# A change to a kernel

A Trainium2 kernel in raw Bass. Each change is traced through the code before it is run; then its result is given, and at the end why.

## The inputs

From the reference program:

~~~python
kernel_name = 'mk_gnn_preln_d1_gnn_r32_da4fb7'
~~~

The reference program's inputs, by name, type and shape:

~~~text
x: float32 [50000, 160]
src: int32 [50000]
dst: int32 [50000]
edge_attr_32: float32 [50000, 32]
node_vec1: float32 [50000, 1]
L0_gnn_W1: float32 [64, 8, 64]
L0_gnn_W2: float32 [32, 8, 64]
L0_gnn_W3: float32 [64, 8, 32]
L0_gnn_W4: float32 [32, 8, 32]
L0_gnn_Wm: float32 [160, 160]
L0_gnn_bm: float32 [160]
L0_gnn_Wu: float32 [320, 160]
L0_gnn_bu: float32 [160]
~~~

## The kernel

This version passes the check below. Parts that the changes do not touch are left out, as marked.

~~~python
import concourse.bass as bass
from concourse import mybir
from contextlib import ExitStack
F32 = mybir.dt.float32
BF16 = mybir.dt.bfloat16
I32 = mybir.dt.int32
ALU = mybir.AluOpType
ACT = mybir.ActivationFunctionType
N = 50000
S0, V0 = 64, 32
D = S0 + 3 * V0
EB = 8
DE = EB + 3 * EB
EPS = 1e-5
P = 128
G = 4
T = -(-N // (P * G)) * G
NB = T // G
NPAD = P * T
# ... lines 20 to 44 stand in the diff
        self.slot = u % RING
        self.par = u % 2
        self.turn = i * (UNROLL // RING) + u // RING
def after(k, n):
# ... lines 49 to 64 stand in the diff
        def sb(name, shape, dt):
            return ctx.enter_context(nc.sbuf_tensor(name, shape, dt))
        def sem(name):
            return ctx.enter_context(nc.semaphore(name))
        h_dram = nc.dram_tensor("h_dram", (NPAD, D), F32, kind="Internal").ap()
        et_dram = nc.dram_tensor("et_dram", (NB * 3 * DE, W), BF16, kind="Internal").ap()
        ident = sb("ident", [P, P], F32)
# ... lines 72 to 81 stand in the diff
        wma = sb("wma", [P, D], F32)
        wmb = sb("wmb", [P, D], F32)
        wmta = sb("wmta", [P, 2, P], F32)
        wmtb = sb("wmtb", [P, 2, P], F32)
        wub = sb("wub", [P, 2, D], F32)
        wfa = sb("wfa", [P, D], F32)
        wfb = sb("wfb", [P, D], F32)
        wta = sb("wta", [P, D], F32)
        wtb = sb("wtb", [P, D], F32)
        perm_a = sb("perm_a", [P, D], F32)
        perm_b = sb("perm_b", [V0, D], F32)
        src_i = sb("src_i", [P, NB, G], I32)
        dst_i = sb("dst_i", [P, NB, G], I32)
        part_i = sb("part_i", [P, 2, NB, G], I32)
        src_f = sb("src_f", [P, NB, 2, G], F32)
        src_b = sb("src_b", [P, NB, 2, G], BF16)
        prod = sb("prod", [P, 2, PRODUCTS, W], F32)
        prod_flat = prod[:, :, :, :].rearrange("p a b c -> p (a b c)")
# ... lines 100 to 106 stand in the diff
        er_s = sb("er_s", [P, 2, G, DE], F32)
        et_w = sb("et_w", [3 * DE, RING, W], BF16)
# ... lines 109 to 112 left out
        eps = sb("eps", [P, 1], F32)
        hta = sb("hta", [P, 2, W], F32)
        htb = sb("htb", [P, 2, W], F32)
# ... lines 116 to 121 stand in the diff
        count = sb("count", [P, G], F32)
        shift = sb("shift", [P, G], F32)
        row_f = sb("row_f", [P, 2, G], F32)
        m_s = sb("m_s", [P, G, D], F32)
        dd_s = sb("dd_s", [P, 2, G, D], F32)
        dst_slot = sb("dst_slot", [P, 2, G], I32)
        srcf_slot = sb("srcf_slot", [P, 2, 2, G], F32)
# ... lines 129 to 142 stand in the diff
        s_passed = sem("pool_waits_passed")
        s_passed_v = sem("vector_waits_passed")
# ... lines 145 to 151 left out
        s_h = sem("node_relu")
        s_ht_ps = sem("node_transposed")
        s_ht = sem("node_transposed_copied")
        s_base_ps = sem("node_product")
        s_base = sem("node_base")
        s_split = sem("edge_split_chain")
        s_ep = sem("edge_split")
        s_et_ps = sem("edge_transposed")
        s_et = sem("edge_transposed_copied")
# ... lines 161 to 165 left out
        s_mslot = sem("src_slots_ready")
        s_gath = [sem(f"h_gathered{q}") for q in range(2)]
# ... lines 168 to 173 stand in the diff
        s_md = sem("messages_in_psum")
        s_mdc = sem("messages_copied")
# ... lines 176 to 179 left out
        def rows(ap, p0, p1, width, g):
            return ap.rearrange("(p t) c -> p (t c)", t=T)[p0:p1, bass.ds(g * (G * width), G * width)]
        x_head = x[0:(P - 1) * T, :]
        e_head = e[0:(P - 1) * T, :]
        def tail_rows(ap, width, g):
            return ap[(P - 1) * T:N, :].rearrange("(p t) c -> p (t c)", p=1)[:, bass.ds(g * (G * width), G * width)]
        N_WLOAD = [0]
# ... lines 187 to 200 stand in the diff
                    sp.dma_start(d[0:SPLIT, :], rows(head, 0, SPLIT, width, g)).then_inc(s[q], 16)
                    sp.dma_start(d[SPLIT:P - 1, :], rows(head, SPLIT, P - 1, width, g)).then_inc(s[q], 16)
                    if full:
                        sp.dma_start(d[P - 1:P, :], tail_rows(whole, width, g)).then_inc(s[q], 16)
                    else:
                        sp.sem_inc(s[q], 16)
            def store(g, q):
                sp.wait_ge(s_h, g + 1)
                sp.dma_start(rows(h_dram, 0, P, D, g), h_s[:, q].rearrange("p g c -> p (g c)")).then_inc(s_hst[q], 16)
                sp.wait_ge(s_et, g + 1)
                sp.dma_start(et_dram[bass.ds(g * (3 * DE), 3 * DE), :], et_w[:, q, :]).then_inc(s_est[q], 16)
                sp.wait_ge(s_base, g + 1)
                sp.dma_start(rows(out, 0, P, D, g), base_s[:, q].rearrange("p g c -> p (g c)")).then_inc(s_bst[q], 16)
            AHEAD = RING - 1
# ... lines 215 to 223 stand in the diff
                    node_block(i * RING + (q + 1), (q + 1) % RING, True)
            for g in range(43, 50):
                node_block(g, g % RING, g + AHEAD < B_FULL)
            with sp.Fori(7, 13) as i:
                for q in range(RING):
                    node_block(i * RING + (q + 1), (q + 1) % RING, False)
            for g in range(NB - AHEAD, NB):
                store(g, g % RING)
            for q in range(RING):
# ... lines 233 to 245 stand in the diff
            pool.memset(ident_b[:, :], 0.0).then_inc(s_const, 1)
            pool.memset(pick[:, :], 0.0).then_inc(s_const, 1)
            pool.memset(sum_b[:, :], 0.0).then_inc(s_const, 1)
            pool.memset(upto[:, :], 1.0).then_inc(s_const, 1)
            pool.iota(dump_row[:, :], [[0, 1]], base=DUMP, channel_multiplier=1,
                      allow_small_or_imprecise_dtypes=True).then_inc(s_const, 1)
            pool.wait_ge(s_const, 6)
            for m in (ident, ident_b):
                pool.affine_select(out=m[:, :], in_=m[:, :], compare_op=ALU.not_equal, fill=1.0, base=0,
                                   pattern=[[-1, P]], channel_multiplier=1).then_inc(s_const, 1)
            pool.affine_select(out=upto[:, :], in_=upto[:, :], compare_op=ALU.is_ge, fill=0.0, base=0,
                               pattern=[[-1, P]], channel_multiplier=1).then_inc(s_const, 1)
            for n in range(3):
                pool.affine_select(out=pick[:, :], in_=pick[:, :], compare_op=ALU.not_equal, fill=1.0, base=-DE * n,
                                   pattern=[[-1, DE]], channel_multiplier=1).then_inc(s_const, 1)
                pool.wait_ge(s_const, 10 + n)
            for n in range(4):
                pool.affine_select(out=sum_b[:, :], in_=sum_b[:, :], compare_op=ALU.not_equal, fill=1.0, base=-V0 * n,
                                   pattern=[[-1, V0]], channel_multiplier=1).then_inc(s_const, 1)
                pool.wait_ge(s_const, 13 + n)
            def wait(s, value):
                pool.wait_ge(s, value)
                pool.sem_inc(s_passed, 1)
            def split(b):
# ... lines 270 to 272 left out
                wait(s_e[b.slot], (b.turn + 1) * 48)
                if after(b.g, 2):
                    wait(s_et_ps, b.g - 1)
                part, rest, e_in = ep_s[:, b.par], er_s[:, b.par], e_s[:, b.slot]
                link(pool.tensor_copy(part[:, :, 0, :], e_in), 1)
                link(pool.tensor_tensor(rest, e_in, part[:, :, 0, :], ALU.subtract), 2)
# ... lines 279 to 285 stand in the diff
                    in_offset=bass.IndirectOffsetOnAxis(ap=dst_slot[:, q, t:t + 1], axis=0),
                ).then_inc(s_gath[q], 16)
            def scatter(k, q, t):
                if t in (0, 2):
                    wait(s_mdc, k * 4 + 3 + t // 2)
                if after(k, 1) or t > 0:
# ... lines 292 to 296 left out
            for q in range(RING):
                pool.wait_ge(s_hst[q], 16 * (NB // RING))
# ... lines 299 to 302 left out
            for q in range(RING):
                pool.wait_ge(s_bst[q], 16 * (NB // RING))
            def edge_block(k, q, with_gather=True):
                if with_gather:
                    wait(s_aux, k * AUX + 2)
                    wait(s_dslot, k + 3)
                if after(k, 2):
                    wait(s_rows, k - 1)
                for t in range(G):
                    if with_gather:
                        gather(k + 2, q, t)
                    if after(k, 2):
                        scatter(k - 2, q, t)
            for k in range(4):
                edge_block(k, k % 2)
            with pool.Fori(2, NB // 2 - 1) as i:
                for q in range(2):
                    edge_block(i * 2 + q, q)
            for k in range(NB - 2, NB + 2):
                edge_block(k, k % 2, with_gather=False)
# ... lines 323 to 357 stand in the diff
                    act.wait_ge(s_rstd, b.g - 1)
                nc.scalar.activation(std[:, b.par, :], mv[:, b.par, :, 1], ACT.Sqrt, bias=eps[:, 0:1],
                                     scale=1.0).then_inc(s_std, 1)
            def relu(b):
                act.wait_ge(s_z, b.g + 1)
                if after(b.g, RING):
                    act.wait_ge(s_hst[b.slot], b.turn * 16)
                nc.scalar.activation(h_s[:, b.slot, :, 0:S0], z_s[:, b.par, :, 0:S0], ACT.Relu)
                nc.scalar.activation(h_s[:, b.slot, :, S0:D].rearrange("p g (i c) -> p g i c", i=3),
                                     z_s[:, b.par, :, S0:D].rearrange("p g (c i) -> p g i c", i=3),
                                     ACT.Relu).then_inc(s_h, 1)
            def copy_transposed(b):
                act.wait_ge(s_ht_ps, b.g + 1)
                if after(b.g, 2):
                    act.wait_ge(s_base_ps, b.g - 1)
                nc.scalar.activation(hta[:, b.par, :], ps[:, b.par, :], ACT.Copy)
                nc.scalar.activation(htb[0:V0, b.par, :], ps[0:V0, 2, :], ACT.Copy).then_inc(s_ht, 1)
                act.wait_ge(s_et_ps, b.g + 1)
# ... lines 376 to 383 stand in the diff
            def slot_src(k, q):
                nc.scalar.activation(srcf_slot[:, q].rearrange("p a g -> p (a g)"),
# ... lines 386 to 406 stand in the diff
                    act.wait_ge(s_scat, (k - 1) * (G * 16))
                j = n % 2
                dest = m_s[:, 2 * j:2 * j + 2, :] if n < 2 else dd_s[:, q, 2 * j:2 * j + 2, :]
                nc.scalar.activation(dest, ps[:, 7, 0:2 * D].rearrange("p (a b) -> p a b", a=2), ACT.Copy).then_inc(s_mdc, 1)
            def copy_tp(k):
                act.wait_ge(s_contr, k + 1)
                if after(k, 1):
                    act.wait_ge(s_md, (k - 1) * 4 + 2)
# ... lines 415 to 421 stand in the diff
                    copy_tp(k - 1)
                if nxt:
                    if prev:
                        act.wait_ge(s_same, k)
                    slot_src(k + 1, o)
# ... lines 427 to 508 stand in the diff
                    last = v.bn_stats(out=stats[:, b.par, t, :], in_=x_s[:, b.slot, t, :])
# ... lines 510 to 512 left out
                for t in range(G):
                    last = v.bn_aggr(out=mv[:, b.par, t, :], in_=stats[:, b.par, t, :])
                last.then_inc(s_var, 1)
            def normalise(b):
                dve.wait_ge(s_std, b.g + 1)
                v.reciprocal(rstd[:, b.par, :], std[:, b.par, :]).then_inc(s_rstd, 1)
                dve.wait_ge(s_rstd, b.g + 1)
                if after(b.g, 2):
                    dve.wait_ge(s_h, b.g - 1)
# ... lines 522 to 525 left out
            def add_base(b):
                dve.wait_ge(s_base_ps, b.g + 1)
                if after(b.g, RING):
                    dve.wait_ge(s_bst[b.slot], b.turn * 16)
                for j in range(2):
                    last = v.tensor_tensor(base_s[:, b.slot, 2 * j:2 * j + 2, :],
# ... lines 532 to 553 stand in the diff
                                    pair, ALU.mult)
                    last = v.tensor_tensor(prod[:, q, f + 2:f + 4, :], op[:, Y3:Y3 + 2, :], pair, ALU.mult)
                last.then_inc(s_prod, 1)
            def owners(k, q):
                dve.wait_ge(s_rep, k * STEPS + OWNERS + 1)
                dve.wait_ge(s_mslot, k + 1)
# ... lines 560 to 566 stand in the diff
                dve.wait_ge(s_prod, k * STEPS + OWNERS + 1)
                v.scalar_tensor_tensor(out=shift[:, :], in0=count[:, :], scalar=1.5, in1=srcf_slot[:, q, 1, :],
                                       op0=ALU.is_gt, op1=ALU.mult).then_inc(s_shift, 1)
                dve.wait_ge(s_shift, k + 1)
                v.tensor_tensor(row_f[:, q, :], shift[:, :], srcf_slot[:, q, 0, :], ALU.add).then_inc(s_same, 1)
            def row_numbers(k, q):
                dve.wait_ge(s_same, k + 1)
# ... lines 574 to 598 stand in the diff
            last.then_inc(s_wt_ps, 1)
            pe.wait_ge(s_wt_sb, 1)
            for n in range(2):
                mm(ps[:, 2 + n, 0:D], wmta[:, n, :], wub[:, 0, :], start=True, stop=False)
# ... lines 603 to 637 stand in the diff
                if n == 0:
                    pe.wait_ge(s_gath[q], (c + 1) * (G * 16))
                    for t in range(G):
                        r = nc.tensor.transpose(ps[:, 6, P * t:P * (t + 1)], hg[:, q, t, 0:P], ident[:, :])
                elif n == 1:
# ... lines 643 to 649 stand in the diff
                    pe.wait_ge(s_etl[q], (c + 1) * 16)
                if u == OWNERS:
# ... lines 652 to 686 stand in the diff
                if u == EV2:
                    for j in range(2):
                        for i3 in range(3):
                            last = mm(tp_v[i3], sum_b[:, :], pr[:, FIRST[EV0 + i3] + 2 + j, :], start=False, stop=(j == 1))
                    last.then_inc(s_contr, 1)
            def messages(k, q, n):
                if n == 0:
                    pe.wait_ge(s_tp, k + 1)
                if n > 0 or after(k, 1):
                    pe.wait_ge(s_mdc, k * 4 + n)
                for t in (2 * (n % 2), 2 * (n % 2) + 1):
                    o = ps[:, 7, D * (t % 2):D * (t % 2 + 1)]
                    if n < 2:
                        mm(o, tpa[:, P * t:P * (t + 1)], wfa[:, :], start=True, stop=False)
                        last = mm(o, tpb[:, P * t:P * (t + 1)], wfb[:, :], start=False, stop=True)
# ... lines 702 to 721 stand in the diff
            edge_block(1, 1, 0)
            with pe.Fori(1, NB // 2 - 1) as i:
                for q in range(2):
                    edge_block(i * 2 + q, q, i)
# ... lines 726 to 731 stand in the diff
        "L0_gnn_bm", "L0_gnn_Wu", "L0_gnn_bu"]
# ... lines 733 to 746 left out
~~~

## The check

Each version is built for the chip and then run in the instruction-level simulator with its race detector on. The run must end, and the outputs must be finite and agree with the reference within bounds. A version can fail by a data race, a semaphore race, a deadlock, NaN or inf, wrong values, a read of memory that it has not written, or a refusal by the build. The simulator fills memory that was never written with NaN and refuses most reads of bytes that still belong to an earlier tile.

## Change 1, to the kernel above

~~~diff
--- before.py
+++ after.py
@@ -20,25 +20,24 @@
 TAIL = N - (P - 1) * T
 B_FULL = TAIL // G
 SPLIT = 112
-W = G * P
-DUMP = N
-assert TAIL % G == 0 and NPAD >= N + P
 RING = 7
 UNROLL = 2 * RING
 assert NB % UNROLL == 0
-STEPS = 7
-ES_A, ES_B, ES_C, OWNERS, EV0, EV1, EV2 = range(STEPS)
-REPS = {ES_A: (0, 1), ES_B: (2, 4), ES_C: (3, 5), EV0: (6, 7), EV1: (8, 9), EV2: (10, 11)}
-CHUNKS = {ES_A: 2, ES_B: 4, ES_C: 4, OWNERS: 0, EV0: 4, EV1: 4, EV2: 4}
+STEPS = 6
+ES0, ES1, OWNERS, EV0, EV1, EV2 = range(STEPS)
+REPS = {ES0: (0,), ES1: (1,), EV0: (2, 3), EV1: (4, 5), EV2: (6, 7)}
+CHUNKS = {ES0: 5, ES1: 5, OWNERS: 0, EV0: 4, EV1: 4, EV2: 4}
 FIRST = [sum(CHUNKS[v] for v in range(u)) for u in range(STEPS)]
 PRODUCTS = sum(CHUNKS.values())
-XS, XV, Y3 = 0, 1, 4
-OPERANDS = 6
-AUX_STEP = {0: 0, 4: 1, 5: 2, 6: 3}
-MD_STEP = {2: 0, 4: 1, 5: 2, 6: 3}
+XS, XV, Y3 = 0, 2, 5
+OPERANDS = 7
+BY_DMA = ((XS, 0), (XS + 1, V0), (XV, S0))
+AUX_STEP = {0: 0, 3: 1, 4: 2, 5: 3}
 AUX = 4
-def nothing(b):
-    pass
+MD_STEP = {1: (2, 3), 3: (1, 0), 4: (1, 1), 5: (1, 2)}
+W = G * P
+DUMP = N
+assert TAIL % G == 0 and NPAD >= N + P and S0 == 2 * V0 and P == 4 * V0
 class At:
     def __init__(self, i, u):
         self.g = i * UNROLL + u
@@ -49,16 +48,17 @@
     return not isinstance(k, int) or k >= n
 def pass_over_nodes(engine, *stages):
     for u in range(UNROLL):
-        for j, stage in enumerate(stages[:u + 1]):
-            stage(At(0, u - j))
+        for stage, lag in stages:
+            if u >= lag:
+                stage(At(0, u - lag))
     with engine.Fori(1, NB // UNROLL) as i:
         for u in range(UNROLL):
-            for j, stage in enumerate(stages):
-                stage(At(i, u - j))
-    for u in range(len(stages) - 1):
-        for j, stage in enumerate(stages):
-            if j > u:
-                stage(At(NB // UNROLL - 1, UNROLL + u - j))
+            for stage, lag in stages:
+                stage(At(i, u - lag))
+    for u in range(max(lag for _, lag in stages)):
+        for stage, lag in stages:
+            if u < lag:
+                stage(At(NB // UNROLL - 1, UNROLL + u - lag))
 def tp_message_passing(nc, x, src, dst, e, w1, w2, w3, w4, wm, bm, wu, bu, out):
     ctx = ExitStack()
     with ctx:
@@ -72,10 +72,10 @@
         ident_b = sb("ident_b", [P, P], BF16)
         upto = sb("upto", [P, P], F32)
         pick = sb("pick", [3 * DE, DE], BF16)
-        rep = sb("rep", [3 * DE, 12, P], BF16)
+        rep = sb("rep", [3 * DE, 8, P], BF16)
         sum_b = sb("sum_b", [P, V0], F32)
         dump_row = sb("dump_row", [P, 1], F32)
-        w1c = sb("w1c", [P, 4, S0], F32)
+        w1c = sb("w1c", [P, 2, 2, S0], F32)
         w2c = sb("w2c", [P, 2, S0], F32)
         w4c = sb("w4c", [P, 2, V0], F32)
         w3c = sb("w3c", [P, 2, P], F32)
@@ -100,7 +100,7 @@
         ring_cols = RING * G * D
         x_s, h_s = (prod_flat[:, n * ring_cols:(n + 1) * ring_cols].rearrange("p (r g d) -> p r g d", r=RING, g=G)
                     for n in range(2))
-        z_s = sb("z_s", [P, 2, G, D], F32)
+        z_s = prod_flat[:, 2 * ring_cols:2 * ring_cols + 2 * G * D].rearrange("p (q g d) -> p q g d", q=2, g=G)
         base_s = sb("base_s", [P, RING, G, D], F32)
         e_s = sb("e_s", [P, RING, G, DE], F32)
         ep_s = sb("ep_s", [P, 2, G, 3, DE], BF16)
@@ -116,6 +116,7 @@
         et = sb("et", [3 * DE, 2, W], BF16)
         hg = sb("hg", [P, 2, G, D], F32)
         operand = sb("operand", [P, 2, OPERANDS, W], F32)
+        ht_raw = sb("ht_raw", [P, W], F32)
         tpa = sb("tpa", [P, W], F32)
         tpb = sb("tpb", [P, W], F32)
         same = sb("same", [P, 2, G, P], F32)
@@ -129,14 +130,19 @@
         srcb_slot = sb("srcb_slot", [P, 2, 2, G], BF16)
         row_slot = sb("row_slot", [P, 2, G], I32)
         ps = ctx.enter_context(nc.psum_tensor("ps", [P, 8, W], F32))
-        def pair_of(q, u):
-            n = 2 * ((q * STEPS + u) % 2)
+        def pair_of(u):
+            n = 2 * (u % 2)
             return ps[:, n:n + 2, :]
         n_et = ps[0:3 * DE, 7, 0:W // 2].bitcast(BF16)
+        s_wuload = sem("node_weights_loaded")
         s_wload = sem("weights_loaded")
         s_iload = sem("indices_loaded")
         s_const = sem("pool_constants")
+        s_zero = sem("weights_zeroed")
+        s_pad = sem("indices_padded")
         s_prep = sem("vector_prep")
+        s_wt = sem("node_weights_ready")
+        s_scaled = sem("tensor_product_weights_ready")
         s_wt_ps = sem("weights_transposed")
         s_wt_sb = sem("weights_copied")
         s_tables = sem("tables_ready")
@@ -168,6 +174,7 @@
         s_rep = sem("edge_replicated")
         s_prod = sem("products_ready")
         s_contr = sem("products_contracted")
+        s_oper = [sem(f"operands_replicated{q}") for q in range(2)]
         s_aux = sem("aux_in_psum")
         s_auxc = sem("aux_copied")
         s_tp = sem("tensor_product_copied")
@@ -187,14 +194,6 @@
         block = ctx.enter_context(nc.Block())
         @block.sync
         def _(sp):
-            for table, flat in ((src_i, src), (dst_i, dst)):
-                if table is src_i:
-                    sp.wait_ge(s_prep, 2)
-                v = table[:, :, :].rearrange("p b g -> p (b g)")
-                head = flat[0:(P - 1) * T].rearrange("(p t) -> p t", t=T)
-                sp.dma_start(v[0:SPLIT, :], head[0:SPLIT, :]).then_inc(s_iload, 16)
-                sp.dma_start(v[SPLIT:P - 1, :], head[SPLIT:P - 1, :]).then_inc(s_iload, 16)
-                sp.dma_start(v[P - 1:P, 0:TAIL], flat[(P - 1) * T:N].rearrange("(p t) -> p t", p=1)).then_inc(s_iload, 16)
             def load(g, q, full):
                 for dst_t, head, whole, width, s in ((x_s, x_head, x, D, s_x), (e_s, e_head, e, DE, s_e)):
                     d = dst_t[:, q].rearrange("p g c -> p (g c)")
@@ -215,9 +214,16 @@
             def node_block(g, q, full):
                 load(g + AHEAD, (q + AHEAD) % RING, full)
                 store(g, q)
-            sp.wait_ge(s_prep, 4)
             for g in range(AHEAD):
                 load(g, g, True)
+            for table, flat in ((src_i, src), (dst_i, dst)):
+                if table is src_i:
+                    sp.wait_ge(s_pad, 1)
+                v = table[:, :, :].rearrange("p b g -> p (b g)")
+                head = flat[0:(P - 1) * T].rearrange("(p t) -> p t", t=T)
+                sp.dma_start(v[0:SPLIT, :], head[0:SPLIT, :]).then_inc(s_iload, 16)
+                sp.dma_start(v[SPLIT:P - 1, :], head[SPLIT:P - 1, :]).then_inc(s_iload, 16)
+                sp.dma_start(v[P - 1:P, 0:TAIL], flat[(P - 1) * T:N].rearrange("(p t) -> p t", p=1)).then_inc(s_iload, 16)
             node_block(0, 0, True)
             with sp.Fori(0, 6) as i:
                 for q in range(RING):
@@ -233,13 +239,22 @@
                 sp.wait_ge(s_est[q], 16 * (NB // RING))
             def load_et(k, q):
                 sp.dma_start(et[:, q, :], et_dram[bass.ds(k * (3 * DE), 3 * DE), :]).then_inc(s_etl[q], 16)
+            def replicate_operands(k, q):
+                sp.wait_ge(s_auxc, k * AUX + 1)
+                for slot, row in BY_DMA:
+                    for r in range(4):
+                        sp.dma_start(operand[V0 * r:V0 * (r + 1), q, slot, :],
+                                     ht_raw[row:row + V0, :]).then_inc(s_oper[q], 16)
             load_et(0, 0)
             load_et(1, 1)
+            replicate_operands(0, 0)
+            replicate_operands(1, 1)
             with sp.Fori(1, NB // 2) as i:
                 for q in range(2):
                     k = i * 2 + q
                     sp.wait_ge(s_rep, (k - 2) * STEPS + STEPS)
                     load_et(k, q)
+                    replicate_operands(k, q)
         @block.gpsimd
         def _(pool):
             pool.memset(ident[:, :], 0.0).then_inc(s_const, 1)
@@ -279,7 +294,7 @@
                 link(pool.tensor_copy(part[:, :, 1, :], rest), 3)
                 link(pool.tensor_tensor(rest, rest, part[:, :, 1, :], ALU.subtract), 4)
                 pool.tensor_copy(part[:, :, 2, :], rest).then_inc(s_ep, 1)
-            pass_over_nodes(pool, split)
+            pass_over_nodes(pool, (split, 0))
             def gather(k, q, t):
                 pool.indirect_dma_start(
                     out=hg[:, q, t, :], out_offset=None, in_=h_dram,
@@ -323,35 +338,32 @@
             pool.wait_ge(s_scat, NB * G * 16)
         @block.scalar
         def _(act):
-            def ld(dst_ap, src_ap):
-                act.dma_start(dst_ap, src_ap).then_inc(s_wload, 16)
-                N_WLOAD[0] += 16
-            act.wait_ge(s_prep, 1)
-            for b in range(EB):
-                ld(w1c[S0 * (b % 2):S0 * (b % 2 + 1), b // 2, :], w1[:, b, :])
-                ld(w2c[V0 * (b % 4):V0 * (b % 4 + 1), b // 4, :], w2[:, b, :])
-                ld(w4c[V0 * (b % 4):V0 * (b % 4 + 1), b // 4, :], w4[:, b, :])
+            def ld(dst_ap, src_ap, s=s_wload):
+                act.dma_start(dst_ap, src_ap).then_inc(s, 16)
+                if s is s_wload:
+                    N_WLOAD[0] += 16
+            def in_order(dst_a, dst_b, mat, s=s_wload):
+                vec = mat[S0:D, :].rearrange("(c i) n -> c i n", i=3)
+                ld(dst_a[0:S0, :], mat[0:S0, :], s)
+                ld(dst_a[S0:S0 + V0, :], vec[:, 0, :], s)
+                ld(dst_a[S0 + V0:P, :], vec[:, 1, :], s)
+                ld(dst_b[0:V0, :], vec[:, 2, :], s)
+            act.wait_ge(s_zero, 1)
+            in_order(wta, wtb, wu[0:D, :], s_wuload)
+            ld(wtb[V0:V0 + 1, :], bu.rearrange("(o n) -> o n", o=1), s_wuload)
+            act.wait_ge(s_zero, 2)
+            for r in range(4):
+                rows_r = slice(V0 * r, V0 * (r + 1))
+                for j in range(2):
+                    ld(w1c[rows_r, j, :, :], w1[:, 4 * j + r, :].rearrange("(h a) c -> a h c", h=2))
+                ld(w2c[rows_r, :, :], w2.rearrange("a (j r) c -> r a j c", r=4)[r])
+                ld(w4c[rows_r, :, :], w4.rearrange("a (j r) c -> r a j c", r=4)[r])
             ld(w3c[0:S0, :, :], w3.rearrange("a (j b) c -> a j (b c)", j=2))
-            def in_order(dst_a, dst_b, mat):
-                vec = mat[S0:D, :].rearrange("(c i) n -> c i n", i=3)
-                ld(dst_a[0:S0, :], mat[0:S0, :])
-                ld(dst_a[S0:S0 + V0, :], vec[:, 0, :])
-                ld(dst_a[S0 + V0:P, :], vec[:, 1, :])
-                ld(dst_b[0:V0, :], vec[:, 2, :])
             in_order(wma, wmb, wm)
             ld(wmb[V0:V0 + 1, :], bm.rearrange("(o n) -> o n", o=1))
             ld(wmb[S0:P, :], wm[0:S0, :])
-            in_order(wta, wtb, wu[0:D, :])
-            ld(wtb[V0:V0 + 1, :], bu.rearrange("(o n) -> o n", o=1))
             ld(wub[:, 0, :], wu[D:D + P, :])
             ld(wub[0:D - P, 1, :], wu[D + P:2 * D, :])
-            act.wait_ge(s_wt_ps, 1)
-            nc.scalar.activation(wmta[:, :, :], ps[:, 0, 0:2 * P].rearrange("p (a b) -> p a b", a=2), ACT.Copy)
-            nc.scalar.activation(wmtb[0:V0, :, :], ps[0:V0, 1, 0:2 * P].rearrange("p (a b) -> p a b", a=2),
-                                 ACT.Copy).then_inc(s_wt_sb, 1)
-            act.wait_ge(s_wt_ps, 2)
-            nc.scalar.activation(wfa[:, :], ps[:, 2, 0:D], ACT.Copy)
-            nc.scalar.activation(wfb[:, :], ps[:, 3, 0:D], ACT.Copy).then_inc(s_wt_sb, 1)
             def deviation(b):
                 act.wait_ge(s_var, b.g + 1)
                 if after(b.g, 2):
@@ -376,8 +388,16 @@
                 if after(b.g, RING):
                     act.wait_ge(s_est[b.slot], b.turn * 16)
                 nc.scalar.activation(et_w[:, b.slot, :], n_et, ACT.Copy).then_inc(s_et, 1)
-            pass_over_nodes(act, deviation, relu, copy_transposed)
+            pass_over_nodes(act, (copy_transposed, 2), (deviation, 0), (relu, 1))
+            act.wait_ge(s_wt_ps, 1)
+            nc.scalar.activation(wmta[:, :, :], ps[:, 0, 0:2 * P].rearrange("p (a b) -> p a b", a=2), ACT.Copy)
+            nc.scalar.activation(wmtb[0:V0, :, :], ps[0:V0, 1, 0:2 * P].rearrange("p (a b) -> p a b", a=2),
+                                 ACT.Copy).then_inc(s_wt_sb, 1)
+            act.wait_ge(s_wt_ps, 2)
+            nc.scalar.activation(wfa[:, :], ps[:, 2, 0:D], ACT.Copy)
+            nc.scalar.activation(wfb[:, :], ps[:, 3, 0:D], ACT.Copy).then_inc(s_wt_sb, 1)
             act.wait_ge(s_tables, 1)
+            act.wait_ge(s_iload, 96)
             def slot_dst(k, q):
                 nc.scalar.activation(dst_slot[:, q, :], dst_i[:, bass.ds(k, 1), :].rearrange("p b g -> p (b g)"),
                                      ACT.Copy).then_inc(s_dslot, 1)
@@ -386,21 +406,23 @@
                                      src_f[:, bass.ds(k, 1)].rearrange("p b a g -> p (b a g)"), ACT.Copy)
                 nc.scalar.activation(srcb_slot[:, q].rearrange("p a g -> p (a g)"),
                                      src_b[:, bass.ds(k, 1)].rearrange("p b a g -> p (b a g)"), ACT.Copy).then_inc(s_mslot, 1)
-            def copy_aux(k, q, n):
+            def copy_aux(k, q, n, turn):
                 act.wait_ge(s_aux, k * AUX + n + 1)
                 if n == 0:
-                    for r in range(2):
-                        last = nc.scalar.activation(operand[S0 * r:S0 * (r + 1), q, XS, :], ps[0:S0, 6, :], ACT.Copy)
-                    for i3 in range(2):
-                        for r in range(4):
-                            last = nc.scalar.activation(operand[V0 * r:V0 * (r + 1), q, XV + i3, :],
-                                                        ps[S0 + V0 * i3:S0 + V0 * (i3 + 1), 6, :], ACT.Copy)
+                    if after(k, 1):
+                        act.wait_ge(s_oper[1 - q], (turn + 1) * (4 * len(BY_DMA) * 16))
+                    if after(k, 2):
+                        act.wait_ge(s_prod, (k - 1) * STEPS)
+                    nc.scalar.activation(ht_raw[:, :], ps[:, 6, :], ACT.Copy).then_inc(s_auxc, 1)
+                    act.wait_ge(s_auxc, k * AUX + 1)
+                    for r in range(4):
+                        nc.scalar.activation(operand[V0 * r:V0 * (r + 1), q, XV + 1, :], ht_raw[S0 + V0:P, :], ACT.Copy)
                 elif n == 1:
                     for r in range(4):
                         last = nc.scalar.activation(operand[V0 * r:V0 * (r + 1), q, XV + 2, :], ps[0:V0, 6, :], ACT.Copy)
+                    last.then_inc(s_auxc, 1)
                 else:
-                    last = nc.scalar.activation(operand[:, q, Y3 + n - 2, :], ps[:, 6, :], ACT.Copy)
-                last.then_inc(s_auxc, 1)
+                    nc.scalar.activation(operand[:, q, Y3 + n - 2, :], ps[:, 6, :], ACT.Copy).then_inc(s_auxc, 1)
             def copy_md(k, q, n):
                 act.wait_ge(s_md, k * 4 + n + 1)
                 if n == 2 and after(k, 2):
@@ -415,7 +437,7 @@
                 nc.scalar.activation(tpa[:, :], ps[:, 4, :], ACT.Copy)
                 nc.scalar.activation(tpb[0:V0, :], ps[0:V0, 5, :], ACT.Copy)
                 nc.scalar.activation(tpb[S0:P, :], ps[S0:P, 5, :], ACT.Copy).then_inc(s_tp, 1)
-            def edge_block(k, q, nxt=True, nxt2=True):
+            def edge_block(k, q, c, nxt=True, nxt2=True):
                 o = 1 - q
                 prev = after(k, 1)
                 if prev:
@@ -427,82 +449,67 @@
                 if nxt2:
                     act.wait_ge(s_aux, k * AUX + 2)
                     slot_dst(k + 2, q)
-                if nxt and prev:
-                    act.wait_ge(s_prod, k * STEPS)
-                for n in range(4):
-                    if nxt:
-                        copy_aux(k + 1, o, n)
+                if nxt:
+                    copy_aux(k + 1, o, 0, c)
+                if after(k, 2):
+                    copy_md(k - 2, q, 3)
+                for n in range(3):
                     if prev:
                         copy_md(k - 1, o, n)
+                    if nxt:
+                        copy_aux(k + 1, o, n + 1, c)
             slot_dst(0, 0)
             slot_dst(1, 1)
             slot_src(0, 0)
             for n in range(AUX):
-                copy_aux(0, 0, n)
-            for k in range(4):
-                edge_block(k, k % 2)
-            with act.Fori(2, NB // 2 - 1) as i:
+                copy_aux(0, 0, n, None)
+            edge_block(0, 0, 0)
+            edge_block(1, 1, 0)
+            with act.Fori(1, NB // 2 - 1) as i:
                 for q in range(2):
-                    edge_block(i * 2 + q, q)
-            edge_block(NB - 2, 0, nxt2=False)
-            edge_block(NB - 1, 1, nxt=False, nxt2=False)
+                    edge_block(i * 2 + q, q, i)
+            edge_block(NB - 2, 0, NB // 2 - 1, nxt2=False)
+            edge_block(NB - 1, 1, NB // 2 - 1, nxt=False, nxt2=False)
             copy_tp(NB - 1)
+            copy_md(NB - 2, 0, 3)
             for n in range(4):
                 copy_md(NB - 1, 1, n)
         @block.vector
         def _(dve):
             v = nc.vector
-            for m in (w3c[:, :, :], wmb[:, :], wub[:, :, :], wtb[:, :], wmtb[:, :, :]):
+            v.memset(wtb[:, :], 0.0).then_inc(s_zero, 1)
+            for m in (w3c[:, :, :], wmb[:, :], wub[:, :, :], wmtb[:, :, :]):
                 last = v.memset(m, 0.0)
+            last.then_inc(s_zero, 1)
+            for m, value in ((htb[:, :, :], 0.0), (tpb[:, :], 0.0), (perm_a[:, :], 0.0), (perm_b[:, :], 0.0),
+                             (eps[:, :], EPS), (dst_i[:, :, :], 0)):
+                last = v.memset(m, value)
             last.then_inc(s_prep, 1)
-            v.memset(dst_i[:, :, :], 0)
-            v.memset(eps[:, :], EPS)
-            v.memset(tpb[:, :], 0.0)
             dve.wait_ge(s_const, 6)
             v.tensor_scalar(src_i[:, :, :].rearrange("p b g -> p (b g)"),
-                            dump_row[:, 0:1].to_broadcast([P, T]), 0.0, None, ALU.add).then_inc(s_prep, 1)
-            v.memset(htb[:, :, :], 0.0).then_inc(s_prep, 1)
-            v.memset(x_s[:, :, :, :], 0.0)
-            v.memset(e_s[:, :, :, :], 0.0).then_inc(s_prep, 1)
-            dve.wait_ge(s_prep, 4)
+                            dump_row[:, 0:1].to_broadcast([P, T]), 0.0, None, ALU.add).then_inc(s_pad, 1)
+            dve.wait_ge(s_prep, 1)
             v.memset(tpb[V0:V0 + 1, :], 1.0)
-            v.memset(htb[V0:V0 + 1, :, :], 1.0).then_inc(s_prep, 1)
-            dve.wait_ge(s_const, 12)
-            for r in range(12):
-                if r < 4:
-                    cols, n = pick[:, 2 * r:2 * r + 2], S0
-                elif r < 6:
-                    cols, n = pick[:, 4 * (r - 4):4 * (r - 4) + 4], V0
-                else:
-                    i3, j = (r - 6) // 2, (r - 6) % 2
-                    cols, n = pick[:, EB:DE].rearrange("k (b i) -> k i b", i=3)[:, i3, 4 * j:4 * j + 4], V0
-                v.tensor_copy(rep[:, r, :].rearrange("k (b a) -> k b a", a=n),
-                              cols[:, :, None].to_broadcast([3 * DE, P // n, n]))
-            dve.wait_ge(s_wload, N_WLOAD[0])
-            half = 0.5 ** 0.5
-            for m, scale in ((w1c, (S0 * EB) ** -0.5 * half), (w2c, (3.0 * V0 * EB) ** -0.5 * half),
-                             (w4c, (V0 * EB) ** -0.5 * half), (w3c, (S0 * EB) ** -0.5 * half)):
-                v.tensor_scalar(m[:, :, :], m[:, :, :], scale, None, ALU.mult)
-            v.memset(perm_a[:, :], 0.0)
-            v.memset(perm_b[:, :], 0.0).then_inc(s_prep, 1)
-            dve.wait_ge(s_prep, 6)
+            v.memset(htb[V0:V0 + 1, :, :], 1.0)
             dve.wait_ge(s_const, 9)
             v.tensor_copy(perm_a[0:S0, 0:S0], ident[0:S0, 0:S0])
-            for i3, (m, r0) in enumerate(((perm_a, S0), (perm_a, S0 + V0), (perm_b, 0))):
+            for m, r0, i3 in ((perm_a, S0, 0), (perm_a, S0 + V0, 1), (perm_b, 0, 2)):
                 last = v.tensor_copy(m[r0:r0 + V0, S0:D].rearrange("r (c i) -> r i c", i=3)[:, i3, :],
                                      ident[r0:r0 + V0, r0:r0 + V0])
             last.then_inc(s_prep, 1)
-            dve.wait_ge(s_prep, 7)
+            dve.wait_ge(s_prep, 2)
+            dve.wait_ge(s_wuload, 80)
             v.tensor_tensor(wta[:, :], wta[:, :], perm_a[:, :], ALU.add)
-            v.tensor_tensor(wtb[0:V0, :], wtb[0:V0, :], perm_b[:, :], ALU.add).then_inc(s_prep, 1)
-            dve.wait_ge(s_iload, 96)
-            v.tensor_copy(src_f[:, :, 0, :], src_i[:, :, :])
-            v.tensor_scalar(part_i[:, 0], src_i[:, :, :], 8, 8, ALU.logical_shift_right, ALU.logical_shift_left)
-            v.tensor_scalar(part_i[:, 1], src_i[:, :, :], 255, None, ALU.bitwise_and).then_inc(s_prep, 1)
-            dve.wait_ge(s_prep, 9)
-            v.tensor_scalar(src_f[:, :, 1, :], src_f[:, :, 0, :], -1.0, dump_row[:, 0:1], ALU.mult, ALU.add)
-            v.tensor_copy(src_b[:, :, 0, :], part_i[:, 0])
-            v.tensor_copy(src_b[:, :, 1, :], part_i[:, 1]).then_inc(s_tables, 1)
+            v.tensor_tensor(wtb[0:V0, :], wtb[0:V0, :], perm_b[:, :], ALU.add).then_inc(s_wt, 1)
+            dve.wait_ge(s_const, 12)
+            for r in range(8):
+                if r < 2:
+                    cols = pick[:, 4 * r:4 * r + 4]
+                else:
+                    i3, j = (r - 2) // 2, (r - 2) % 2
+                    cols = pick[:, EB:DE].rearrange("k (b i) -> k i b", i=3)[:, i3, 4 * j:4 * j + 4]
+                v.tensor_copy(rep[:, r, :].rearrange("k (b a) -> k b a", a=V0),
+                              cols[:, :, None].to_broadcast([3 * DE, 4, V0]))
             def statistics(b):
                 dve.wait_ge(s_x[b.slot], (b.turn + 1) * 48)
                 for t in range(G):
@@ -532,22 +539,34 @@
                                            ps[:, 3 + 2 * b.par + j, 0:2 * D].rearrange("p (a b) -> p a b", a=2),
                                            x_s[:, b.slot, 2 * j:2 * j + 2, :], ALU.add)
                 last.then_inc(s_base, 1)
-            pass_over_nodes(dve, statistics, normalise, nothing, add_base)
-            def products(k, q, u):
+            pass_over_nodes(dve, (statistics, 0), (normalise, 1), (add_base, 3))
+            dve.wait_ge(s_iload, 96)
+            v.tensor_copy(src_f[:, :, 0, :], src_i[:, :, :])
+            v.tensor_scalar(part_i[:, 0], src_i[:, :, :], 8, 8, ALU.logical_shift_right, ALU.logical_shift_left)
+            v.tensor_scalar(part_i[:, 1], src_i[:, :, :], 255, None, ALU.bitwise_and).then_inc(s_prep, 1)
+            dve.wait_ge(s_prep, 3)
+            v.tensor_scalar(src_f[:, :, 1, :], src_f[:, :, 0, :], -1.0, dump_row[:, 0:1], ALU.mult, ALU.add)
+            v.tensor_copy(src_b[:, :, 0, :], part_i[:, 0])
+            v.tensor_copy(src_b[:, :, 1, :], part_i[:, 1]).then_inc(s_tables, 1)
+            dve.wait_ge(s_wload, N_WLOAD[0])
+            half = 0.5 ** 0.5
+            for m, scale in ((w1c[:, :, :, :], (S0 * EB) ** -0.5 * half), (w2c[:, :, :], (3.0 * V0 * EB) ** -0.5 * half),
+                             (w4c[:, :, :], (V0 * EB) ** -0.5 * half), (w3c[:, :, :], (S0 * EB) ** -0.5 * half)):
+                last = v.tensor_scalar(m, m, scale, None, ALU.mult)
+            last.then_inc(s_scaled, 1)
+            def products(k, q, c, u):
                 dve.wait_ge(s_rep, k * STEPS + u + 1)
                 if u == 0:
                     dve.wait_ge(s_auxc, (k + 1) * AUX)
+                    dve.wait_ge(s_oper[q], (c + 1) * (4 * len(BY_DMA) * 16))
                     if after(k, 2):
                         dve.wait_ge(s_contr, k - 1)
-                pair = pair_of(q, u)
+                pair = pair_of(u)
                 op = operand[:, q]
                 f = FIRST[u]
-                if u == ES_A:
-                    last = v.tensor_tensor(prod[:, q, f:f + 2, :], op[:, XS:XS + 1, :].to_broadcast([P, 2, W]), pair, ALU.mult)
-                elif u in (ES_B, ES_C):
-                    v.tensor_tensor(prod[:, q, f, :], op[:, XS, :], pair[:, 0, :], ALU.mult)
-                    last = v.tensor_tensor(prod[:, q, f + 1:f + 4, :], op[:, XV:XV + 3, :],
-                                           pair[:, 1:2, :].to_broadcast([P, 3, W]), ALU.mult)
+                if u in (ES0, ES1):
+                    last = v.tensor_tensor(prod[:, q, f:f + 5, :], op[:, XS:XS + 5, :],
+                                           pair[:, 0:1, :].to_broadcast([P, 5, W]), ALU.mult)
                 else:
                     i3 = u - EV0
                     v.tensor_tensor(prod[:, q, f:f + 2, :], op[:, XV + i3:XV + i3 + 1, :].to_broadcast([P, 2, W]),
@@ -560,7 +579,7 @@
                 if after(k, 2):
                     dve.wait_ge(s_md, (k - 2) * 4 + 4)
                 for t in range(G):
-                    last = v.scalar_tensor_tensor(out=same[:, q, t, :], in0=pair_of(q, OWNERS)[:, 0, P * t:P * (t + 1)],
+                    last = v.scalar_tensor_tensor(out=same[:, q, t, :], in0=pair_of(OWNERS)[:, 0, P * t:P * (t + 1)],
                                                   scalar=srcf_slot[:, q, 0, t:t + 1], in1=upto[:, :],
                                                   op0=ALU.is_equal, op1=ALU.mult, accum_out=count[:, t:t + 1])
                 last.then_inc(s_prod, 1)
@@ -574,25 +593,54 @@
                 if after(k, 2):
                     dve.wait_ge(s_scat, (k - 1) * (G * 16))
                 v.tensor_copy(row_slot[:, q, :], row_f[:, q, :]).then_inc(s_rows, 1)
-            def edge_block(k, q):
+            def edge_block(k, q, c):
                 for u in range(STEPS):
                     if u == OWNERS:
                         owners(k, q)
                     else:
-                        products(k, q, u)
+                        products(k, q, c, u)
                     if u == EV0 and after(k, 1):
                         row_numbers(k - 1, 1 - q)
             for k in range(2):
-                edge_block(k, k)
+                edge_block(k, k, 0)
             with dve.Fori(1, NB // 2) as i:
                 for q in range(2):
-                    edge_block(i * 2 + q, q)
+                    edge_block(i * 2 + q, q, i)
             row_numbers(NB - 1, 1)
         @block.tensor
         def _(pe):
             mm = nc.tensor.matmul
+            pe.wait_ge(s_const, 16)
+            pe.wait_ge(s_wt, 1)
+            def transposes(b):
+                pe.wait_ge(s_h, b.g + 1)
+                if after(b.g, 1):
+                    pe.wait_ge(s_ht, b.g)
+                for t in range(G):
+                    nc.tensor.transpose(ps[:, b.par, P * t:P * (t + 1)], h_s[:, b.slot, t, 0:P], ident[:, :])
+                for t in range(G):
+                    last = nc.tensor.transpose(ps[0:V0, 2, P * t:P * (t + 1)], h_s[:, b.slot, t, P:D], ident[:, :])
+                last.then_inc(s_ht_ps, 1)
+                pe.wait_ge(s_ep, b.g + 1)
+                if after(b.g, 1):
+                    pe.wait_ge(s_et, b.g)
+                for t in range(G):
+                    last = nc.tensor.transpose(n_et[:, P * t:P * (t + 1)],
+                                               ep_s[:, b.par, t].rearrange("p a b -> p (a b)"), ident_b[:, :])
+                last.then_inc(s_et_ps, 1)
+            def product(b):
+                pe.wait_ge(s_ht, b.g + 1)
+                if after(b.g, 2):
+                    pe.wait_ge(s_base, b.g - 1)
+                for t in range(G):
+                    o = ps[:, 3 + 2 * b.par + t // 2, D * (t % 2):D * (t % 2 + 1)]
+                    mm(o, hta[:, b.par, P * t:P * (t + 1)], wta[:, :], start=True, stop=False)
+                    last = mm(o, htb[:, b.par, P * t:P * (t + 1)], wtb[:, :], start=False, stop=True)
+                last.then_inc(s_base_ps, 1)
+            pass_over_nodes(pe, (product, 1), (transposes, 0))
+            pe.wait_ge(s_base, NB)
+            pe.wait_ge(s_et, NB)
             pe.wait_ge(s_wload, N_WLOAD[0])
-            pe.wait_ge(s_const, 16)
             for n, m in enumerate((wma, wmb)):
                 nc.tensor.transpose(ps[:, 0, P * n:P * (n + 1)], m[:, 0:P], ident[:, :])
                 last = nc.tensor.transpose(ps[0:D - P, 1, P * n:P * (n + 1)], m[:, P:D], ident[:, :])
@@ -603,35 +651,7 @@
                 last = mm(ps[:, 2 + n, 0:D], wmtb[:, n, :], wub[:, 1, :], start=False, stop=True)
             last.then_inc(s_wt_ps, 1)
             pe.wait_ge(s_wt_sb, 2)
-            pe.wait_ge(s_prep, 8)
-            def transposes(b):
-                pe.wait_ge(s_h, b.g + 1)
-                if after(b.g, 1):
-                    pe.wait_ge(s_ht, b.g)
-                for t in range(G):
-                    nc.tensor.transpose(ps[:, b.par, P * t:P * (t + 1)], h_s[:, b.slot, t, 0:P], ident[:, :])
-                for t in range(G):
-                    last = nc.tensor.transpose(ps[0:V0, 2, P * t:P * (t + 1)], h_s[:, b.slot, t, P:D], ident[:, :])
-                last.then_inc(s_ht_ps, 1)
-                pe.wait_ge(s_ep, b.g + 1)
-                if after(b.g, 1):
-                    pe.wait_ge(s_et, b.g)
-                for t in range(G):
-                    last = nc.tensor.transpose(n_et[:, P * t:P * (t + 1)],
-                                               ep_s[:, b.par, t].rearrange("p a b -> p (a b)"), ident_b[:, :])
-                last.then_inc(s_et_ps, 1)
-            def product(b):
-                pe.wait_ge(s_ht, b.g + 1)
-                if after(b.g, 2):
-                    pe.wait_ge(s_base, b.g - 1)
-                for t in range(G):
-                    o = ps[:, 3 + 2 * b.par + t // 2, D * (t % 2):D * (t % 2 + 1)]
-                    mm(o, hta[:, b.par, P * t:P * (t + 1)], wta[:, :], start=True, stop=False)
-                    last = mm(o, htb[:, b.par, P * t:P * (t + 1)], wtb[:, :], start=False, stop=True)
-                last.then_inc(s_base_ps, 1)
-            pass_over_nodes(pe, transposes, product)
-            pe.wait_ge(s_base, NB)
-            pe.wait_ge(s_et, NB)
+            pe.wait_ge(s_scaled, 1)
             def aux(k, q, c, n):
                 if after(k, 1) or n > 0:
                     pe.wait_ge(s_auxc, k * AUX + n)
@@ -643,7 +663,7 @@
                     for t in range(G):
                         r = nc.tensor.transpose(ps[0:V0, 6, P * t:P * (t + 1)], hg[:, q, t, P:D], ident[:, :])
                 else:
-                    r = mm(ps[:, 6, :], w3c[:, n - 2, :], operand[:, q, XS, :], start=True, stop=True)
+                    r = mm(ps[:, 6, :], w3c[:, n - 2, :], ht_raw[:, :], start=True, stop=True)
                 r.then_inc(s_aux, 1)
             def replicate(k, q, c, u):
                 if u == 0:
@@ -652,35 +672,29 @@
                     pe.wait_ge(s_mslot, k + 1)
                 if after(k, 1) or u >= 2:
                     pe.wait_ge(s_prod, k * STEPS + u - 1)
-                pair = pair_of(q, u)
+                pair = pair_of(u)
                 if u == OWNERS:
                     for t in range(G):
                         for n in range(2):
                             last = mm(pair[:, 0, P * t:P * (t + 1)], srcb_slot[:, q, n, t:t + 1].to_broadcast([P, P]),
                                       ident_b[:, :], start=(n == 0), stop=(n == 1))
                 else:
-                    for j in range(2):
-                        last = mm(pair[:, j, :], rep[:, REPS[u][j], :], et[:, q, :], start=True, stop=True)
+                    for j, r in enumerate(REPS[u]):
+                        last = mm(pair[:, j, :], rep[:, r, :], et[:, q, :], start=True, stop=True)
                 last.then_inc(s_rep, 1)
             tp_s = [ps[0:S0, 4, :], ps[S0:P, 5, :]]
             tp_v = [ps[S0:S0 + V0, 4, :], ps[S0 + V0:P, 4, :], ps[0:V0, 5, :]]
             def contract(k, q, u):
                 pe.wait_ge(s_prod, k * STEPS + u + 1)
-                if u == ES_A and after(k, 1):
+                if u == ES0 and after(k, 1):
                     pe.wait_ge(s_tp, k)
                 pr = prod[:, q]
                 f = FIRST[u]
-                if u == ES_A:
+                if u in (ES0, ES1):
                     for h in range(2):
-                        mm(tp_s[h], w1c[:, h, :], pr[:, f + h, :], start=True, stop=False)
-                elif u == ES_B:
-                    mm(tp_s[0], w1c[:, 2, :], pr[:, f, :], start=False, stop=False)
+                        mm(tp_s[h], w1c[:, u, h, :], pr[:, f + h, :], start=(u == ES0), stop=False)
                     for i3 in range(3):
-                        mm(tp_v[i3], w4c[:, 0, :], pr[:, f + 1 + i3, :], start=True, stop=False)
-                elif u == ES_C:
-                    mm(tp_s[1], w1c[:, 3, :], pr[:, f, :], start=False, stop=False)
-                    for i3 in range(3):
-                        mm(tp_v[i3], w4c[:, 1, :], pr[:, f + 1 + i3, :], start=False, stop=False)
+                        mm(tp_v[i3], w4c[:, u, :], pr[:, f + 2 + i3, :], start=(u == ES0), stop=False)
                 else:
                     for j in range(2):
                         mm(tp_s[j], w2c[:, j, :], pr[:, f + j, :], start=False, stop=(u == EV2))
@@ -702,20 +716,21 @@
                     else:
                         last = mm(o, same[:, q, t, :], m_s[:, t, :], start=True, stop=True)
                 last.then_inc(s_md, 1)
-            CONTRACT = {ES_A: [], ES_B: [], ES_C: [ES_A], OWNERS: [ES_B], EV0: [ES_C], EV1: [EV0], EV2: [EV1]}
+            CONTRACT = {OWNERS: ES0, EV0: ES1, EV1: EV0, EV2: EV1}
             def edge_block(k, q, c, nxt=True):
                 o = 1 - q
-                prev = after(k, 1)
                 for u in range(STEPS):
                     replicate(k, q, c, u)
-                    if u == 0 and prev:
+                    if u == 0 and after(k, 1):
                         contract(k - 1, o, EV2)
-                    for w in CONTRACT[u]:
-                        contract(k, q, w)
+                    if u in CONTRACT:
+                        contract(k, q, CONTRACT[u])
+                    if u in MD_STEP:
+                        ago, n = MD_STEP[u]
+                        if after(k, ago):
+                            messages(k - ago, o if ago == 1 else q, n)
                     if nxt and u in AUX_STEP:
                         aux(k + 1, o, c + q, AUX_STEP[u])
-                    if prev and u in MD_STEP:
-                        messages(k - 1, o, MD_STEP[u])
             for n in range(AUX):
                 aux(0, 0, 0, n)
             edge_block(0, 0, 0)
@@ -726,6 +741,7 @@
             edge_block(NB - 2, 0, NB // 2 - 1)
             edge_block(NB - 1, 1, NB // 2 - 1, nxt=False)
             contract(NB - 1, 1, EV2)
+            messages(NB - 2, 0, 3)
             for n in range(4):
                 messages(NB - 1, 1, n)
 _INS = ["x", "src", "dst", "edge_attr_32", "L0_gnn_W1", "L0_gnn_W2", "L0_gnn_W3", "L0_gnn_W4", "L0_gnn_Wm",
~~~

### Trace

1. Hunks in order.
   - Constants: `STEPS` 7→6, ES_A/B/C become ES0/ES1, `OPERANDS` 7, `BY_DMA`, new `MD_STEP`.
   - `pass_over_nodes` takes (stage, lag) pairs.
   - Buffers: `rep` 12→8, `w1c` 4-D, `z_s` becomes a view of `prod`, `ht_raw` is new, `pair_of(u)`.
   - Semaphores: `s_wuload`, `s_zero`, `s_pad`, `s_wt`, `s_scaled`, `s_oper[2]`.
   - Sync: x/e loads come before the indices; `replicate_operands` is new.
   - Scalar: weight loads reordered, Wm fold moved after the node pass, `copy_aux` and `copy_md` reordered.
   - Vector: setup split, x_s/e_s memsets gone, five-wide products.
   - Tensor: node pass first, `w3c` times `ht_raw`, contract and message schedule changed.

2. Space. `operand` grows 2·512·4 = 4096 bytes and `ht_raw` adds 2048. `z_s` frees 2·4·160·4 = 5120 and `rep` frees 4·128·2 = 1024. `PRODUCTS` is 5+5+0+4+4+4 = 22, as before (2+4+4+0+4+4+4). The net growth is 0 bytes.

3. Does `z_s` overlap x_s or h_s? ring_cols = 7·4·160 = 4480. x_s is 0..4480, h_s 4480..8960, z_s 8960..10240, inside 2·22·512 = 22528. Products overwrite this later. The gathers sit behind the pool's `wait_ge(s_hst[q], 16 * (NB // RING))`; a product needs `s_auxc`, which follows those gathers. The z readers are ACT relus, ordered before `s_h` and so before PE's `s_base` wait. No overlap in time.

4. Removed memset of x_s/e_s: is partition 127 ever unwritten? T = 392, NB = 98, TAIL = 216, B_FULL = 54. Blocks 0..5 load full in the first loop and block 6 by `node_block(0, 0, True)`, so all 7 slots get partition 127. Non-full blocks reuse old finite rows there.

5. Node pass lags. The prologue runs a stage when u >= lag, the epilogue when u < lag, so each stage covers 0..97 once. ACT step u runs copy_transposed(u-2), deviation(u), relu(u-1). PE step u runs product(u-1), transposes(u).
   - Cycle? transposes(b) needs relu(b), at ACT step b+1 behind copy_transposed(b-1), which needs only transposes(b-1) and product(b-3). product(b-1) needs copy_transposed(b-1) and add_base(b-3). add_base(b-3), at DVE step b, sits behind normalise(b-1), which needs deviation(b-1) at ACT step b-1. All references point back.
   - Banks 0..2 are released by `s_ht`, 7 by `s_et`, 3..6 by `s_base`.

6. Setup reads. `wtb` is zeroed, then loaded after `s_zero` 1. `s_wuload` gets 5·16 = 80, the value waited for. `s_prep` counts 1 (memsets), 2 (perm), 3 (part_i), matching waits 1, 2, 3. perm memsets precede the copies through `wait_ge(s_prep, 1)`. Index loads follow `s_pad`, which comes from a DVE op after the dst_i memset. The ones row of htb is written before `s_wt`, where PE starts. `rep` is written after `s_wt`: does PE read it unordered? `pe.wait_ge(s_scaled, 1)` stands before any replicate, and that increment comes later on DVE. ACT now reads dst_i behind `wait_ge(s_iload, 96)`.

7. Wm fold after the pass. PE writes banks 0..3 after `s_base` and `s_et` reach NB; `s_et` is issued after the bank 0..2 copies on ACT. `wmtb` was zeroed before `s_zero` 2, which ACT waited on. Weight scaling follows `s_wload`.

8. Weight maths. w1c rows 32r..32r+31 at [j,h] hold a = 32h+row, b = 4j+r. rep r<2 replicates pick columns 4j..4j+3, each over 32 rows. Operand slots 0 and 1 hold scalars 0..31 and 32..63, four times. So `w1c[:, u, h, :]` against product f+h sums every (a,b) once. The h=0 and h=1 halves go to `tp_s[0]` and `tp_s[1]`; `wmb[S0:P]` repeats wm rows 0..63, so they add later. Vector slots 2,3,4 pair with `w4c[:, u, :]` at f+2+i3. FIRST = 0,5,10,10,14,18. w3c rows 64..127 are zero, so `ht_raw` there contributes zero if finite, and it is.
   - Accumulation: tp outputs occupy separate quadrants of banks 4 and 5 with start only at ES0. `first_mm` clears per bank and quadrant, as the Trainium skill's PSUM page states. No group loses its bits.

9. Is `op[:, XS:XS+5]` times a broadcast of `pair[:, 0:1]` legal? One PSUM tensor input only, SBUF output, shape [128,5,512]. Legal by that page.

10. Pair banks. STEPS is even, so parity follows u. replicate(k,0) waits s_prod 6k-1, which covers EV1 of k-1, last user of banks 0,1. u=1 waits 6k, covering EV2. OWNERS takes bank 0 after ES0 at s_prod 6k+1.

11. New DMAs into `operand[q]`: could they overwrite slots still read by products(k-2)? sp waits `s_rep` before them. For k=2 that is 6, all of block 0. Closed by that chain, and ACT's writes to slots 3..6 lie behind the same wait.

12. `ht_raw` reuse. copy_aux(k+1,0) waits `s_oper[q]` ≥ (c+1)·192; block k issues 12 DMAs, 12·16 = 192, with c = k//2. k=0: `s_oper[0]` 192. k=1: `s_oper[1]` 192. k=2: c=1, 384. k=96: c=48, 9408. PE's aux 2,3 reads ended before ACT's copies of them. ACT's own read follows `wait_ge(s_auxc, k * AUX + 1)`. DVE waits the full count for its own block; the DMA page's warning about partial counts is met, since the next DMAs on that semaphore wait behind copy_aux(k+2,0), later than copy_aux(k+1,0)'s full wait.

13. Message order. PE block k: u1 message (k-2,3), u3..u5 messages (k-1,0..2). ACT block k: aux0, md(k-2,3), md0, aux1, md1, aux2, md2, aux3. PE: aux0, md(k-2,3), md0, aux1, md1, aux2, md2, aux3. The orders match. Does late message 3 read an overwritten m_s? messages(k-1,0) waits s_mdc 4(k-1), so message 3 of k-2 has been copied first. `same[q]` is held by DVE's `s_md` (k-2)·4+4. Trip k=1 has no (k-2). The tail adds messages(NB-2,0,3) and copy_md(NB-2,0,3) before those of 97.

14. Pool cycle? scatter(k-2) at t=2 waits s_mdc 4(k-2)+4, from ACT block k after copy_aux(k+1,0), which needs gather(k+1), issued in pool block k-1. Pool block k-1 needs ACT block k-1 only. copy_md(k-1,2) waits scatters through k-3, from pool block k-1. sp's replicate(k) needs ACT block k-1, and ACT block k needs replicate(k). No cycle results.

15. Left-out lines (scatter's body) are not judged. No fault was found. The riskiest new access is the DMA write into `operand[q]` while products(k-2) may read it; ACT's `act.wait_ge(s_prod, (k - 1) * STEPS)` before the `s_auxc` increment closes it. The forecast is a pass.

Verdict before the run: it passes the check (chance of passing: 86 in 100).

### Result

The version passed the check.

## Why change 1 passed

A near version failed with a data race:

~~~text
RaceCondition: Single-core race (core 0)
READ(src_f) without proper synchronization with prior op WRITE(src_f) which is DVE instruction #1499, but this READ is only synchronized with DVE instructions through #1498.
Prior Instruction I-3606 : DVE TensorCopy wait:S[indices_loaded]>=96 out=[dt.float32@src_f_set:[[784, 128], [8, 98], [1, 4]]] in=[dt.int32@src_i_set:[[392, 128], [1, 392]]] 
Current Instruction I-2559 : ACT Activation out=[dt.float32@srcf_slot_set:[[16, 128], [1, 8]]] in=[dt.float32@src_f_set:[[784, 128], [1, 8]], 0, 1, 0] func=ActivationFunctionType.Copy 
~~~

From that version to this one:

~~~diff
--- before.py
+++ after.py
@@ -397,4 +397,6 @@
             nc.scalar.activation(wfa[:, :], ps[:, 2, 0:D], ACT.Copy)
             nc.scalar.activation(wfb[:, :], ps[:, 3, 0:D], ACT.Copy).then_inc(s_wt_sb, 1)
+            act.wait_ge(s_tables, 1)
+            act.wait_ge(s_iload, 96)
             def slot_dst(k, q):
                 nc.scalar.activation(dst_slot[:, q, :], dst_i[:, bass.ds(k, 1), :].rearrange("p b g -> p (b g)"),
~~~

The easiest place to break is the index tables. This change moves their construction on the vector engine from before the node pass to after it, while ACT copies `src_f` and `src_b` in `slot_src(0, 0)`. The line that keeps this right is `act.wait_ge(s_tables, 1)`. `s_tables` is raised by `v.tensor_copy(src_b[:, :, 1, :], part_i[:, 1])`, the last table write.

The near version lacks that wait and `act.wait_ge(s_iload, 96)`. Its message names the pair: the DVE TensorCopy into `src_f` (#1499, waiting `indices_loaded` >= 96) and the ACT copy of `src_f` into `srcf_slot`. ACT was ordered only through #1498. That is likely the last `add_base`, reached through `pe.wait_ge(s_base, NB)` and `act.wait_ge(s_wt_ps, 1)`; the message does not name it.

The rule comes from the message and from the skill's architecture page: engines run independently unless a semaphore orders them. The `s_iload` wait covers ACT's `dst_i` reads directly. DVE waits for the same 96 before the tables, so `s_tables` implies it too. A version dropping only one of the two waits is not run.

On a chip. No chip run of this version is shown, and a pass in the simulator leaves that open.

The trace in hindsight. The outcome was right, but no step tests the `src_f` read against `s_tables`. Step 6 comes nearest, closing only `dst_i` with `wait_ge(s_iload, 96)`. Steps 11 and 12 correctly close the new `operand` and `ht_raw` accesses.

Step 5, "which needs only transposes(b-1) and product(b-3)": false, `copy_transposed` also waits `s_est[b.slot]`, from the sync stores.

Step 14, "Pool block k-1 needs ACT block k-1 only": false, it also waits `s_aux` from PE and `s_rows` from DVE.

The pass settles the deadlock doubts of both steps in the simulator. Step 15 sets the left-out lines aside.

To carry over. When a change moves a table's construction to a later point on one engine, check that every other engine reading the table still waits on a semaphore raised after its last write.
